# A change to a kernel

A Trainium2 kernel in raw Bass for eight cores. Each change is traced through the code before it is run; then its result is given, and at the end why.

## The inputs

From the reference program:

~~~python
kernel_name = 'mk_hybrid_d1_jaxref_1024_0c121e'
~~~

The reference program's inputs, by name, type and shape, before any split over the cores:

~~~text
L0_attn_a_x: float32 [8, 4096, 1024]
L0_attn_a_Wq: float32 [2048, 1024]
L0_attn_a_Wkv_down: float32 [64, 1024]
L0_attn_a_Wk_up: float32 [2048, 64]
L0_attn_a_Wv_up: float32 [2048, 64]
L0_attn_a_Wo: float32 [1024, 2048]
L0_attn_b_W_A: float32 [1024, 1024]
L0_attn_b_W_B: float32 [1024, 1024]
L0_attn_b_W_C: float32 [1024, 1024]
L0_ffn_signatures_raw: float32 [64, 1024]
L0_ffn_knot_values: float32 [8]
L0_ffn_temperature: float32 [1]
L0_ffn_compress_w1: float32 [1024, 256]
L0_ffn_compress_b1: float32 [256]
L0_ffn_compress_w2: float32 [256, 2]
L0_ffn_compress_b2: float32 [2]
L0_ffn_spline_w1: float32 [64, 2, 16]
L0_ffn_spline_b1: float32 [64, 16]
L0_ffn_spline_w2: float32 [64, 16, 1]
L0_ffn_spline_b2: float32 [64, 1]
L0_ffn_directions: float32 [64, 1024]
L0_ffn_norm_gamma: float32 [1024]
L0_ffn_norm_beta: float32 [1024]
L0_ffn_output_scale: float32 [1]
~~~

## The kernel

This version passes the check below. Parts that the changes do not touch are left out, as marked.

~~~python
import numpy as np
from contextlib import ExitStack
import concourse.bass as bass
import concourse.mybir as mybir
from concourse.bass_utils import run_bass_kernel_spmd
F32 = mybir.dt.float32
BF16 = mybir.dt.bfloat16
AF = mybir.ActivationFunctionType
ALU = mybir.AluOpType
AX = mybir.AxisListType
T = 4096
D = 1024
# ... lines 13 to 26 left out
def build_nc():
    nc = bass.Bass("TRN2", target_bir_lowering=False)
    I = {}
    def inp(name, shape, dt=F32):
        I[name] = nc.dram_tensor(name, shape, dt, kind="ExternalInput").ap()
# ... lines 32 to 44 left out
    xout = nc.dram_tensor("xout", [T, D], F32, kind="ExternalOutput").ap()
    xres = nc.dram_tensor("xres", [T, D], F32, kind="Internal").ap()
# ... lines 47 to 53 left out
    with ExitStack() as stack:
# ... lines 55 to 58 left out
        idn_b = sbt("idn_b", [128, 128], BF16)
# ... lines 60 to 81 left out
        mhalfv = sbt("mhalfv", [128, 2])
# ... lines 83 to 92 left out
        s1A, ssA, m2A, veA, rsA, nbA = [sbt(f"lnA{i}", [128, 2]) for i in range(6)]
        s1B, ssB, m2B, veB, rsB, muB = [sbt(f"lnB{i}", [128, 2]) for i in range(6)]
        s1C, ssC, m2C, veC, rsC, nbC = [sbt(f"lnC{i}", [128, 2]) for i in range(6)]
        cps = sbt("cps", [128, 4])
        cpt = sbt("cpt", [128, 4])
# ... lines 98 to 109 left out
        ohT = sbt("ohT", [64, 256], BF16)
        hm1 = sbt("hm1", [128, 32])
        hm2 = sbt("hm2", [128, 32])
        mgs = sbt("mgs", [128, 4])
        mag = sbt("mag", [128, 2])
        BIG1 = sbt("BIG1", [128, 32768], BF16)
        BIG2 = sbt("BIG2", [128, 32768], BF16)
        WA = sbt("WA", [128, 16384], BF16)
        SCR = sbt("SCR", [128, 6144])
        SCB = sbt("SCB", [128, 8192], BF16)
        psA = pst("psA", [128, 2048])
# ... lines 121 to 123 left out
        S = {n: stack.enter_context(nc.semaphore(n)) for n in SEMS}
# ... lines 125 to 228 left out
        OTp = BIG2[:, 4 * T:8 * T]
# ... lines 230 to 577 left out
        def pe_item(t, x, q):
# ... lines 579 to 607 left out
            else:
# ... lines 609 to 614 left out
                if r < 16:
                    hh, mc = divmod(r, 8)
# ... lines 617 to 721 left out
        def dve_item(v, x):
# ... lines 723 to 726 left out
            elif kind == "s":
# ... lines 728 to 731 left out
                if h:
                    v.wait_ge(S["fb_v"], x + 1)
                    v.scalar_tensor_tensor(JK[jn(a) % 2], VB, 1.0, VB, ALU.mult, ALU.mult,
                                           accum_out=spv[:, w:w + 1]).then_inc(S["sp_j"], 1)
# ... lines 736 to 740 left out
            else:
# ... lines 742 to 744 left out
                if r < 16:
                    hh, mc = divmod(r, 8)
                    dst = lev_out(l)[1][:, mc * 1024 + hh * 512:mc * 1024 + (hh + 1) * 512]
# ... lines 748 to 757 left out
        def dve_spec_dot(v, i, c):
# ... lines 759 to 761 left out
            v.scalar_tensor_tensor(JK[q % 2], WSP[w][:, c * 1024:(c + 1) * 1024], 1.0, VB, ALU.mult, ALU.mult,
                                   accum_out=uf[w][:, c:c + 1]).then_inc(S["sp_j"], 1)
        def dve_spec_u(v, i):
# ... lines 765 to 771 left out
            else:
                v.wait_ge(S[f"sp_u{w}"], NIT - 1)
                ubv = ub[w].rearrange("p (c m) -> p c m", c=8)[:, :, 0]
                v.scalar_tensor_tensor(uf[w][:, 0:8], ubv, 1.0, ubv, ALU.mult, ALU.mult,
                                       accum_out=spv[:, 4 + w:5 + w]).then_inc(S["sp_uu"], 1)
# ... lines 777 to 821 left out
        NG = 16
# ... lines 823 to 828 left out
        scs = SCBf[:, 3592:3736]
# ... lines 830 to 839 left out
        hsb = [WA[:, 11264:13312], WA[:, 13312:15360]]
# ... lines 841 to 845 left out
        R_c = SCR.bitcast(BF16)[:, 0:8192]
# ... lines 847 to 852 stand in the diff
        MI_b = psB_b[:, 0:1024]
# ... lines 854 to 856 left out
        def rs_tile(q, t):
            z = (2 * q + t) % SLOTS
            return SCR[:, z * 1024:(z + 1) * 1024]
# ... lines 860 to 866 left out
        def xnt(q, t):
            o = (2 * q + t) % 4 * 1024
            return XNB[:, o:o + 1024]
        def tr_bank(app, g, t, third):
            return TB[t]
        def sp_tail(y, app):
            src, dst = (I["x"], xres) if app == 0 else (xres, xout)
# ... lines 874 to 881 left out
            def store(g):
                q = app * NG + g
                for t in range(2):
                    y.wait_ge(S["z_v"], 4 * q + 2 * t + 2)
                    y.dma_start(out=dst[g * 256 + t * 128:g * 256 + (t + 1) * 128, :], in_=rs_tile(q, t)
                                ).then_inc(rs_sem(q, t, "st"), 16)
            if app == 0:
                y.wait_ge(S["pw_st"], 80)
                y.wait_ge(S["fb_p"], XU_LAST + 1)
# ... lines 891 to 897 stand in the diff
                if app == 0 and g == 2:
# ... lines 899 to 904 left out
        def pe_scores(t, app, g):
            q = app * NG + g
            if g == 0:
                t.wait_ge(S["cw_ld"], 16)
# ... lines 909 to 914 stand in the diff
                                   sigsT[:, fc * 72:(fc + 1) * 72], start=(fc == 0), stop=(fc == 7))
            ins.then_inc(S["sc_p"], 1)
# ... lines 917 to 924 stand in the diff
                                   xnT[:, fc * 256:(fc + 1) * 256], start=(fc == 0), stop=(fc == 7))
            ins.then_inc(S["cw_p"], 1)
# ... lines 927 to 933 stand in the diff
                                   cw2_b[:, 2 * mc:2 * mc + 2], start=(mc == 0), stop=(mc == 1))
            ins.then_inc(S["cp_p"], 1)
        def pe_oht(t, app, g):
            q = app * NG + g
            t.wait_ge(S["oo_v"], q + 1)
            t.wait_ge(S["cp_v"], q + 1)
            for a in range(2):
                ins = t.transpose(MI_b[0:64, 512 + a * 128:512 + (a + 1) * 128], oh_b[:, a * 64:(a + 1) * 64], idn_b[:])
            ins.then_inc(S["oh_p"], 1)
        def pe_spl(t, app, g):
# ... lines 944 to 947 left out
            for a in range(2):
                ins = t.matmul(MI[:, 384 + a * 64:384 + (a + 1) * 64], ohT[0:64, a * 128:(a + 1) * 128], spl_b[0:64, 0:64],
                               start=True, stop=True)
            for a in range(2):
                ins = t.matmul(MI[:, 148 + a:149 + a], ohT[0:64, a * 128:(a + 1) * 128], spl_b[0:64, 64:65],
                               start=True, stop=True)
            ins.then_inc(S["pm_p"], 1)
# ... lines 955 to 971 stand in the diff
                    t.wait_ge(S["t3_a"], 2 * (g - 2) + a + 1)
                elif app == 1 and g == 0:
                    t.wait_ge(S["t3_a"], 2 * NG)
                if q:
                    t.wait_ge(S["tr_a"], 2 * (q - 1) + a + 1)
                for fc in range(8):
                    ins = t.transpose(TB[a][:, fc * 128:(fc + 1) * 128], xnt(q, a)[:, fc * 128:(fc + 1) * 128], idn_b[:])
                ins.then_inc(S["tr_p"], 1)
# ... lines 980 to 988 left out
        SQ_AT = square_places()
        def act_sq(s, kind, q, a, src, acc):
            n = SQ_AT[kind, q, a]
            if n:
                s.wait_ge(S["sq_a"], n)
            s.activation(JKT, src, AF.Square, accum_out=acc[:, a:a + 1]).then_inc(S["sq_a"], 1)
        def act_sq_x2(s, app, g, a):
            q = app * NG + g
            s.wait_ge(S["x2_v"], 2 * q + a + 1)
            act_sq(s, "a", q, a, rs_tile(q, a), ssA)
        def act_sq_y(s, app, g, a):
            q = app * NG + g
            s.wait_ge(S["y_v"], 2 * q + a + 1)
            act_sq(s, "b", q, a, xnt(q, a), ssB)
        def act_sq_x3(s, g, a):
            s.wait_ge(S["z_v"], 4 * g + 2 * a + 2)
            act_sq(s, "c", g, a, rs_tile(g, a), ssC)
        def act_gelu(s, app, g):
            q = app * NG + g
            s.wait_ge(S["cw_p"], q + 1)
            if q:
                s.wait_ge(S["cp_p"], q)
            for mc in range(2):
                s.activation(hge[:, mc * 256:(mc + 1) * 256], CWB[:, mc * 256:(mc + 1) * 256], AF.Gelu,
# ... lines 1013 to 1022 stand in the diff
        def act_tanh_c(s, app, g):
# ... lines 1024 to 1027 left out
            s.activation(cpt[:], cps[:], AF.Tanh).then_inc(S["tc_a"], 1)
        def act_apply_a(s, app, g):
            q = app * NG + g
# ... lines 1031 to 1037 stand in the diff
                             bias=nbA[:, a:a + 1]).then_inc(S["la_a"], 1)
        def act_tr2(s, app, g):
            q = app * NG + g
            if q:
                s.wait_ge(S["sc_p"], q)
                s.wait_ge(S["cw_p"], q)
# ... lines 1044 to 1052 stand in the diff
                g.wait_ge(S["la_a"], 2 * q + a + 1)
                g.dma_start(out=rs_tile(q, a), in_=I["bet"], accum_op=ALU.add).then_inc(rs_sem(q, a, "be"), 16)
        def dve_ln(v, sem, n, s1, ss, m2, ve):
            v.tensor_tensor(m2[:], s1[:], s1[:], ALU.mult).then_inc(S[sem], 1)
            v.wait_ge(S[sem], n + 1)
            v.scalar_tensor_tensor(ve[:], ss[:], float(D), m2[:], ALU.mult, ALU.subtract).then_inc(S[sem], 1)
            v.wait_ge(S[sem], n + 2)
            v.tensor_scalar(ve[:], ve[:], 1.0 / (D * D), 1e-5, ALU.mult, ALU.add).then_inc(S[sem], 1)
        def dve_x2(v, app, g, a):
            q = app * NG + g
            v.wait_ge(rs_sem(q, a, "ld"), rs_cnt(q, a))
            v.wait_ge(S["wo_p"], 2 * q + a + 1)
# ... lines 1065 to 1071 stand in the diff
            v.wait_ge(S["sq_a"], SQ_AT["a", q, 1] + 1)
            v.wait_ge(S["x2_v"], 2 * q + 2)
            if q:
                v.wait_ge(S["la_a"], 2 * q)
            dve_ln(v, "la_v", 4 * q, s1A, ssA, m2A, veA)
        def dve_nba(v, app, g):
# ... lines 1078 to 1089 stand in the diff
            if q:
                v.wait_ge(S["tc_a"], q)
            v.tensor_tensor(cps[:], MI[:, 144:148], cb2_t[:], ALU.add).then_inc(S["cp_v"], 1)
        RT = 20
        def dve_calib(v, n, src, dst):
            rv = S["rt_v"]
            u = pcs.rearrange("p (s j) -> p s j", j=8)
            v.scalar_tensor_tensor(u, src.unsqueeze(2).to_broadcast([128, 16, 8]), 3.5,
                                   cj_t[:].unsqueeze(1).to_broadcast([128, 16, 8]), ALU.mult, ALU.add).then_inc(rv, 1)
            v.wait_ge(rv, n + 1)
            v.tensor_scalar(pcs[:], pcs[:], 0.0, 1.0, ALU.max, ALU.min).then_inc(rv, 1)
            v.wait_ge(rv, n + 2)
            v.tensor_tensor(u, u, dkn[:].unsqueeze(1).to_broadcast([128, 16, 8]), ALU.mult).then_inc(rv, 1)
            v.wait_ge(rv, n + 3)
            v.reduce_sum(dst, u, axis=AX.X).then_inc(rv, 1)
        def dve_first(v, n, src, dst):
            rv = S["rt_v"]
# ... lines 1107 to 1109 left out
            v.wait_ge(rv, n)
            v.reduce_max(mxs[:, 0:2], s3, axis=AX.X).then_inc(rv, 1)
            v.wait_ge(rv, n + 1)
# ... lines 1113 to 1116 left out
            v.reduce_max(mxs[:, 2:4], e3, axis=AX.X).then_inc(rv, 1)
            v.wait_ge(rv, n + 4)
            v.tensor_tensor(d3, e3, mxs[:, 2:4].unsqueeze(2).to_broadcast([128, 2, 8]), ALU.is_ge).then_inc(rv, 1)
        def dve_route0(v, app, g):
            q = app * NG + g
            v.wait_ge(S["th_a"], q + 1)
            if q:
                v.wait_ge(S["rt_v"], RT * q)
                v.wait_ge(S["oo_v"], q)
            dve_calib(v, RT * q, tcc[:], gts[:])
        def dve_route1(v, app, g):
            dve_first(v, RT * (app * NG + g) + 4, gts, ohc)
        def dve_route2(v, app, g):
            q = app * NG + g
            rv = S["rt_v"]
            n = RT * q
            th3 = thr.rearrange("p (a s) -> p a s", a=2)
            v.wait_ge(rv, n + 9)
            for a in range(2):
                o4 = ohc[:, a * 8:(a + 1) * 8].unsqueeze(2).to_broadcast([128, 8, 8])
                ins = v.tensor_tensor(prd[:, a * 64:(a + 1) * 64].rearrange("p (c l) -> p c l", c=8),
                                      th3[:, a, :].rearrange("p (c l) -> p c l", c=8), o4, ALU.mult)
            ins.then_inc(rv, 1)
# ... lines 1140 to 1149 stand in the diff
                v.wait_ge(S["oh_p"], q)
            for a in range(2):
                ins = v.tensor_tensor(oh_b[:, a * 64:(a + 1) * 64].rearrange("p (c l) -> p c l", c=8),
                                      ohc[:, a * 8:(a + 1) * 8].unsqueeze(2).to_broadcast([128, 8, 8]),
                                      ohl[:, a * 8:(a + 1) * 8].unsqueeze(1).to_broadcast([128, 8, 8]), ALU.mult)
            ins.then_inc(S["oo_v"], 1)
        def dve_oht(v, app, g):
            q = app * NG + g
            v.wait_ge(S["oh_p"], q + 1)
            if q:
                v.wait_ge(S["di_p"], 2 * q)
            v.tensor_copy(ohT[0:64, :], MI_b[0:64, 512:768]).then_inc(S["oh_v"], 1)
        def dve_mag(v, app, g):
            q = app * NG + g
# ... lines 1164 to 1186 stand in the diff
            v.tensor_scalar(mag[:], mgs[:, 2:4], oscb[:], None, ALU.mult).then_inc(mv, 1)
        def dve_y(v, app, g, a):
            q = app * NG + g
# ... lines 1190 to 1236 stand in the diff
            o = (mc % 2) * 256
            return t.matmul(SB[mc // 2 % 2][:, o:o + 256], idn_b[:], bblk(i)[:, mc * 256:(mc + 1) * 256],
                            start=True, stop=last)
# ... lines 1240 to 1247 stand in the diff
                t.wait_ge(S["p1_a"], 4 * i + u - 1)
            for m in range(2):
                mc = 2 * u + m
                ins = pe_add_b(t, i, mc, i == 0)
# ... lines 1252 to 1257 left out
        def act_p1(s, i, u):
            dst = H0.rearrange("p (f n) -> p f n", n=257)[:, 2 * u:2 * u + 2, 1:257] if i == NG - 1 else \
                hbuf[i % 2][:, u * 512:(u + 1) * 512].rearrange("p (f n) -> p f n", f=2)
            s.wait_ge(S["p1_p"], 4 * i + u + 1)
            s.activation(dst, SB[u % 2].rearrange("p (f n) -> p f n", f=2), AF.Identity,
                         scale=isig[:, 0:1]).then_inc(S["p1_a"], 1)
        def pe_xb(t, g, u):
            if g == 0 and u == 0:
                t.wait_ge(S["wb_ld"], 16)
                t.wait_ge(S["sg_v"], 4)
            if u == 0:
                t.wait_ge(S["t3_a"], 2 * g + 2)
            if u < 2 and g:
                t.wait_ge(S["p1_a"], 4 * (g - 1) + u + 3)
            if u >= 2:
                t.wait_ge(S["xb_a"], 4 * g + u - 1)
            for m in range(2):
                mc = 2 * u + m
                for kc in range(8):
                    ins = t.matmul(SB[u % 2][:, m * 256:(m + 1) * 256], WBT[:, kc * 1024 + mc * 128:kc * 1024 + (mc + 1) * 128],
# ... lines 1278 to 1283 stand in the diff
                for fc in range(8):
                    ins = t.transpose(TB[a][:, fc * 128:(fc + 1) * 128],
                                      X3N[:, a * 1024 + fc * 128:a * 1024 + (fc + 1) * 128], idn_b[:])
                ins.then_inc(S["t3_p"], 1)
        def ok(g):
            return 0 <= g < NG
        def pe_tail0(t):
            pe_sigma_c(t)
# ... lines 1292 to 1330 stand in the diff
                s.wait_ge(S["t3_p"], 2 * g)
            for a in range(2):
                s.activation(X3N[:, a * 1024:(a + 1) * 1024], rs_tile(g, a), AF.Identity, scale=rsC[:, a:a + 1],
                             bias=nbC[:, a:a + 1]).then_inc(S["lc_a"], 1)
        def act_tr3(s, g):
            if g:
                s.wait_ge(S["xb_p"], 4 * g)
            for a in range(2):
                s.wait_ge(S["t3_p"], 2 * g + a + 1)
                s.copy(f8(xn3T)[:, :, a * 128:(a + 1) * 128], f8(TB[a])).then_inc(S["t3_a"], 1)
        def act_xb(s, g, u):
            if g == 0 and u == 0:
                s.wait_ge(S["isq_v"], 4)
            if g == 12 and u == 0:
                s.wait_ge(S["wo_p"], 2 * 8)
            s.wait_ge(S["xb_p"], 4 * g + u + 1)
            s.activation(bblk(g)[:, u * 512:(u + 1) * 512], SB[u % 2], AF.Identity,
                         scale=sba).then_inc(S["xb_a"], 1)
        def act_tail0(s):
# ... lines 1350 to 1364 stand in the diff
                if ok(k + 1):
                    act_sq_x2(s, 0, k + 1, 0)
# ... lines 1367 to 1394 stand in the diff
            if g:
                v.wait_ge(S["lc_a"], 2 * g)
            dve_ln(v, "lc_v", 4 * g, s1C, ssC, m2C, veC)
        def dve_nbc(v, g):
            v.wait_ge(S["lc_g"], g + 1)
            v.scalar_tensor_tensor(nbC[:], s1C[:], -1.0 / D, rsC[:], ALU.mult, ALU.mult).then_inc(S["lc_v"], 1)
        def dve_tail0(v):
# ... lines 1402 to 1404 left out
            for k in range(-1, NG + 2):
# ... lines 1406 to 1416 stand in the diff
                if ok(k + 1):
# ... lines 1418 to 1442 stand in the diff
        def pool_tail0(g):
            g.wait_ge(S["at_pv"], NST * NKT)
            g.dma_start(out=cw1_b, in_=I["cw1"]).then_inc(S["cw_ld"], 16)
            g.dma_start(out=f8(ATr), in_=dram8(I["waT"])).then_inc(S["ar_ld"], 16)
# ... lines 1447 to 1456 stand in the diff
        Hv = [H0.rearrange("p (f n) -> p f n", n=257), H1.rearrange("p (f n) -> p f n", n=257)]
        KSW = [R_a, R_b, R_c, R_a]
        def pool_chunk(g):
# ... lines 1460 to 1467 left out
            g.wait_ge(S["z_v"], 4 * NG)
# ... lines 1469 to 1477 stand in the diff
                d = 1 << s
                ps = psA if s % 2 == 0 else psB
                t.wait_ge(S[f"ks_ld{s}"], 16)
                if s == 0:
                    t.wait_ge(S["p1_a"], 4 * NG)
                    t.wait_ge(S["y_v"], 2 * NG)
                    t.wait_ge(S["tr_a"], 2 * NG)
# ... lines 1485 to 1511 stand in the diff
                ps = psA if s % 2 == 0 else psB
                p8 = ps.rearrange("p (f n) -> p f n", f=8)
                src, dst = Hv[s % 2], Hv[(s + 1) % 2]
                if s:
                    v.wait_ge(S["ks_v"], 5 * s)
                else:
                    v.wait_ge(S["p1_a"], 4 * NG)
# ... lines 1519 to 1538 stand in the diff
            if u >= 2:
                t.wait_ge(S["st_a"], 4 * i + u - 1)
            for m in range(2):
                mc = 2 * u + m
                pe_add_b(t, i, mc, False)
# ... lines 1544 to 1548 left out
        def act_step(s, i, u):
            s.wait_ge(S["st_p"], 4 * i + u + 1)
            if u == 0 and i >= 2:
                s.wait_ge(S["wo_p"], 2 * (NG + i - 2) + 2)
            s.activation(hsb[i % 2][:, u * 512:(u + 1) * 512], SB[u % 2], AF.Identity,
                         scale=isig[:, 0:1]).then_inc(S["st_a"], 1)
        def pe_ys(t, g, a):
            q = NG + g
            if a == 0:
# ... lines 1558 to 1666 stand in the diff
        def _(t):
# ... lines 1668 to 1755 left out
~~~

## The check

Each version is built for the chip and then run in the instruction-level simulator with its race detector on. The run must end, and the outputs must be finite and agree with the reference within bounds. A version can fail by a data race, a semaphore race, a deadlock, NaN or inf, wrong values, a read of memory that it has not written, or a refusal by the build. The simulator fills memory that was never written with NaN and refuses most reads of bytes that still belong to an earlier tile.

## Change 1, to the kernel above

~~~diff
--- before.py
+++ after.py
@@ -847,6 +847,8 @@
         R_d = WA[:, 0:8192]
         CT = R_b
         Y = psA[:, 0:1024]
+        Y2 = psA[:, 1024:2048]
+        YT = [Y, Y2]
         TB = [psA_b[:, 2048:3072], psB_b[:, 1024:2048]]
         CWB = psA[:, 1536:2048]
         MI = psB[:, 0:512]
@@ -891,7 +893,7 @@
                 y.dma_start(out=gam_t, in_=I["gam"]).then_inc(S["gb_ld"], 16)
             else:
                 y.wait_ge(S["lc_a"], 2 * NG)
-                y.wait_ge(S["ks_p"], 3)
+                y.wait_ge(S["ks_p"], 12)
                 for z in range(SLOTS):
                     y.wait_ge(S[f"rs_st{z}"], 16 * len(range(z, 2 * NG, SLOTS)))
             for g in range(3):
@@ -909,6 +911,7 @@
             t.wait_ge(S["tr_a"], 2 * q + 2)
             if q:
                 t.wait_ge(S["m_v"], 8 * q)
+                t.wait_ge(S["th_a"], q)
             for a in range(2):
                 for fc in range(8):
                     ins = t.matmul(MI[:, a * 72:(a + 1) * 72], xnT[:, fc * 256 + a * 128:fc * 256 + (a + 1) * 128],
@@ -917,8 +920,10 @@
         def pe_cw(t, app, g):
             q = app * NG + g
             t.wait_ge(S["tr_a"], 2 * q + 2)
-            if q:
-                t.wait_ge(S["ge_a"], 2 * q)
+            if g + 1 < NG:
+                t.wait_ge(S["x2_v"], 2 * q + 4)
+            else:
+                t.wait_ge(S["y_v"], 2 * q)
             for mc in range(2):
                 for fc in range(8):
                     ins = t.matmul(CWB[:, mc * 256:(mc + 1) * 256], cw1_b[:, fc * 256 + mc * 128:fc * 256 + (mc + 1) * 128],
@@ -927,7 +932,6 @@
         def pe_comp(t, app, g):
             q = app * NG + g
             t.wait_ge(S["ge_a"], 2 * q + 2)
-            t.wait_ge(S["sc_v"], q + 1)
             for a in range(2):
                 for mc in range(2):
                     ins = t.matmul(MI[:, 144 + 2 * a:146 + 2 * a], hge[:, mc * 256 + a * 128:mc * 256 + (a + 1) * 128],
@@ -955,17 +959,23 @@
         def pe_dirs(t, app, g, a):
             q = app * NG + g
             if a:
-                t.wait_ge(S["y_v"], 2 * q + 1)
+                t.wait_ge(S["ge_a"], 2 * q + 2)
+                if g + 1 < NG:
+                    t.wait_ge(S["tr_a"], 2 * q + 3)
+                else:
+                    t.wait_ge(S["t3_a"], 2 * (NG - 1))
             elif g + 1 < NG:
-                t.wait_ge(S["x2_v"], 2 * q + 4)
+                t.wait_ge(S["x2_v"], 2 * q + 3)
             else:
                 t.wait_ge(S["y_v"], 2 * q)
             for n in range(2):
-                ins = t.matmul(Y[:, n * 512:(n + 1) * 512], ohT[0:64, a * 128:(a + 1) * 128],
+                ins = t.matmul(YT[a][:, n * 512:(n + 1) * 512], ohT[0:64, a * 128:(a + 1) * 128],
                                dirs_b[:, n * 512:(n + 1) * 512], start=True, stop=True)
             ins.then_inc(S["di_p"], 1)
         def pe_tr2(t, app, g):
             q = app * NG + g
+            if g >= 2:
+                t.wait_ge(S["y_v"], 2 * (q - 2) + 2)
             for a in range(2):
                 t.wait_ge(S["la_a"], 2 * q + a + 1)
                 if app == 0 and g >= 2:
@@ -1013,10 +1023,10 @@
                              bias=cb1_c[:, mc:mc + 1]).then_inc(S["ge_a"], 1)
         def act_tanh_s(s, app, g):
             q = app * NG + g
-            s.wait_ge(S["sc_v"], q + 1)
+            s.wait_ge(S["sc_p"], q + 1)
             if q:
                 s.wait_ge(S["rt_v"], RT * q)
-            sc3 = scs.rearrange("p (a s) -> p a s", a=2)
+            sc3 = MI[:, 0:144].rearrange("p (a s) -> p a s", a=2)
             s.activation(tcc.rearrange("p (a l) -> p a l", a=2), sc3[:, :, 64:72], AF.Tanh, scale=thsc[:])
             s.activation(thr.rearrange("p (a s) -> p a s", a=2), sc3[:, :, 0:64], AF.Tanh,
                          scale=thsc[:]).then_inc(S["th_a"], 1)
@@ -1031,7 +1041,7 @@
             s.wait_ge(S["la_v"], 4 * q + 4)
             for a in range(2):
                 if app == 1 and g == 0:
-                    s.wait_ge(S["sq_p"], NSEQ)
+                    s.wait_ge(S["sq_p"], 2 * NSEQ)
                 if 2 * q + a >= 4:
                     s.wait_ge(S["z_v"], 4 * (q - 2) + 2 * a + 1)
                 s.activation(xnt(q, a), rs_tile(q, a), AF.Identity, scale=rsA[:, a:a + 1],
@@ -1044,9 +1054,9 @@
             for a in range(2):
                 s.wait_ge(S["tr_p"], 2 * q + a + 1)
                 s.copy(f8(xnT)[:, :, a * 128:(a + 1) * 128], f8(TB[a])).then_inc(S["tr_a"], 1)
-        def pool_pow(g, sem_in, n, dst, src, sem_out):
+        def pool_rstd(g, sem_in, n, dst, src, w, sem_out):
             g.wait_ge(S[sem_in], n)
-            g.tensor_tensor(dst[:], src[:], mhalfv[:, 0:2], ALU.pow).then_inc(S[sem_out], 1)
+            g.tensor_tensor(dst, src, mhalfv[:, 0:w], ALU.pow).then_inc(S[sem_out], 1)
         def pool_beta(g, app, gg):
             q = app * NG + gg
             for a in range(2):
@@ -1065,7 +1075,7 @@
             if q and a == 0:
                 v.wait_ge(S["la_v"], 4 * q)
             scale = 1.0 if app == 0 else isig[:, 2:3]
-            v.scalar_tensor_tensor(rs_tile(q, a), Y, scale, rs_tile(q, a), ALU.mult, ALU.add,
+            v.scalar_tensor_tensor(rs_tile(q, a), YT[a], scale, rs_tile(q, a), ALU.mult, ALU.add,
                                    accum_out=s1A[:, a:a + 1]).then_inc(S["x2_v"], 1)
         def dve_lna(v, app, g):
             q = app * NG + g
@@ -1078,12 +1088,6 @@
             q = app * NG + g
             v.wait_ge(S["la_g"], q + 1)
             v.scalar_tensor_tensor(nbA[:], s1A[:], -1.0 / D, rsA[:], ALU.mult, ALU.mult).then_inc(S["la_v"], 1)
-        def dve_sc(v, app, g):
-            q = app * NG + g
-            v.wait_ge(S["sc_p"], q + 1)
-            if q:
-                v.wait_ge(S["th_a"], q)
-            v.tensor_copy(scs, MI[:, 0:144]).then_inc(S["sc_v"], 1)
         def dve_cp(v, app, g):
             q = app * NG + g
             v.wait_ge(S["cp_p"], q + 1)
@@ -1140,10 +1144,14 @@
             v.wait_ge(rv, n + 10)
             v.reduce_sum(tcl.rearrange("p (a l) -> p a l", a=2),
                          prd.rearrange("p (a c l) -> p a l c", a=2, c=8), axis=AX.X).then_inc(rv, 1)
-            v.wait_ge(rv, n + 11)
+        def dve_route3(v, app, g):
+            n = RT * (app * NG + g)
+            v.wait_ge(S["rt_v"], n + 11)
             dve_calib(v, n + 11, tcl[:], gts[:])
+        def dve_route4(v, app, g):
+            n = RT * (app * NG + g)
             dve_first(v, n + 15, gts, ohl)
-            v.wait_ge(rv, n + 20)
+            v.wait_ge(S["rt_v"], n + 20)
         def dve_onehot(v, app, g):
             q = app * NG + g
             if q:
@@ -1164,23 +1172,24 @@
             mv = S["m_v"]
             n = 8 * q
             pr = MI[:, 384:512].rearrange("p (a s) -> p a s", a=2)
-            c3 = cpt.rearrange("p (a i) -> p a i", a=2)
-            h1 = hm1.rearrange("p (a s) -> p a s", a=2)
-            h2 = hm2.rearrange("p (a s) -> p a s", a=2)
             v.wait_ge(S["pm_p"], q + 1)
             v.wait_ge(S["tc_a"], q + 1)
             if q:
                 v.wait_ge(S["y_v"], 2 * q)
+            h1 = hm1.rearrange("p (a s) -> p a s", a=2)
+            h2 = hm2.rearrange("p (a s) -> p a s", a=2)
+            c3 = cpt.rearrange("p (a i) -> p a i", a=2)
             v.tensor_tensor(h1, pr[:, :, 0:16], c3[:, :, 0:1].to_broadcast([128, 2, 16]), ALU.mult).then_inc(mv, 1)
-            v.tensor_tensor(h2, pr[:, :, 16:32], c3[:, :, 1:2].to_broadcast([128, 2, 16]), ALU.mult).then_inc(mv, 1)
-            v.wait_ge(mv, n + 2)
-            v.tensor_tensor(hm1[:], hm1[:], hm2[:], ALU.add).then_inc(mv, 1)
+            v.wait_ge(mv, n + 1)
+            for a in range(2):
+                v.scalar_tensor_tensor(h2[:, a, :], pr[:, a, 16:32], cpt[:, 2 * a + 1:2 * a + 2], h1[:, a, :],
+                                       ALU.mult, ALU.add).then_inc(mv, 1)
             v.wait_ge(mv, n + 3)
-            v.tensor_tensor(h1, h1, pr[:, :, 32:48], ALU.add).then_inc(mv, 1)
+            v.tensor_tensor(h1, h2, pr[:, :, 32:48], ALU.add).then_inc(mv, 1)
             v.wait_ge(mv, n + 4)
-            v.scalar_tensor_tensor(h2, h1, 0.0, pr[:, :, 48:64], ALU.max, ALU.mult).then_inc(mv, 1)
-            v.wait_ge(mv, n + 5)
-            v.reduce_sum(mgs[:, 0:2], h2, axis=AX.X).then_inc(mv, 1)
+            for a in range(2):
+                v.scalar_tensor_tensor(h2[:, a, :], h1[:, a, :], 0.0, pr[:, a, 48:64],
+                                       ALU.max, ALU.mult, accum_out=mgs[:, a:a + 1]).then_inc(mv, 1)
             v.wait_ge(mv, n + 6)
             v.tensor_tensor(mgs[:, 2:4], mgs[:, 0:2], MI[:, 148:150], ALU.add).then_inc(mv, 1)
             v.wait_ge(mv, n + 7)
@@ -1190,47 +1199,51 @@
             if a == 0:
                 v.wait_ge(S["m_v"], 8 * (q + 1))
                 if q:
-                    v.wait_ge(S["lb_v"], 4 * q)
+                    v.wait_ge(S["lb_v"], 8 * q)
             v.wait_ge(S["di_p"], 2 * q + a + 1)
             v.wait_ge(S["tr_p"], 2 * q + a + 1)
-            v.scalar_tensor_tensor(xnt(q, a), Y, mag[:, a:a + 1], xnt(q, a), ALU.mult, ALU.add,
+            v.scalar_tensor_tensor(xnt(q, a), YT[a], mag[:, a:a + 1], xnt(q, a), ALU.mult, ALU.add,
                                    accum_out=s1B[:, a:a + 1]).then_inc(S["y_v"], 1)
-        def dve_lnb(v, app, g):
-            q = app * NG + g
-            v.wait_ge(S["sq_a"], SQ_AT["b", q, 1] + 1)
-            v.wait_ge(S["y_v"], 2 * q + 2)
+        def dve_lnb(v, app, g, a):
+            q = app * NG + g
+            n = 8 * q + 4 * a
+            bv = S["lb_v"]
+            s1, ss, m2, ve, mu = (x[:, a:a + 1] for x in (s1B, ssB, m2B, veB, muB))
+            v.wait_ge(S["sq_a"], SQ_AT["b", q, a] + 1)
+            v.wait_ge(S["y_v"], 2 * q + a + 1)
             if q:
-                v.wait_ge(S["z_v"], 4 * q)
-            dve_ln(v, "lb_v", 4 * q, s1B, ssB, m2B, veB)
-            v.tensor_scalar(muB[:], s1B[:], 1.0 / D, None, ALU.mult).then_inc(S["lb_v"], 1)
+                v.wait_ge(S["z_v"], 4 * q - 2 + 2 * a)
+            v.tensor_tensor(m2, s1, s1, ALU.mult).then_inc(bv, 1)
+            v.tensor_scalar(mu, s1, 1.0 / D, None, ALU.mult).then_inc(bv, 1)
+            v.wait_ge(bv, n + 1)
+            v.scalar_tensor_tensor(ve, ss, float(D), m2, ALU.mult, ALU.subtract).then_inc(bv, 1)
+            v.wait_ge(bv, n + 3)
+            v.tensor_scalar(ve, ve, 1.0 / (D * D), 1e-5, ALU.mult, ALU.add).then_inc(bv, 1)
         def dve_z0(v, app, g, a):
             q = app * NG + g
-            if a == 0:
-                v.wait_ge(S["lb_v"], 4 * q + 4)
-                if app == 0 and g:
-                    v.wait_ge(S["lc_v"], 4 * g)
+            v.wait_ge(S["lb_v"], 8 * q + 4 * a + 2)
+            if a == 0 and app == 0 and g:
+                v.wait_ge(S["lc_v"], 4 * g)
             v.wait_ge(S["z_v"], 4 * q + 2 * a)
             v.scalar_tensor_tensor(tz, xnt(q, a), muB[:, a:a + 1], gam_t, ALU.subtract, ALU.mult).then_inc(S["z_v"], 1)
         def dve_z1(v, app, g, a):
             q = app * NG + g
             v.wait_ge(S["z_v"], 4 * q + 2 * a + 1)
-            v.wait_ge(S["lb_g"], q + 1)
+            v.wait_ge(S["lb_g"], 2 * q + a + 1)
             v.wait_ge(rs_sem(q, a, "be"), rs_cnt(q, a))
             v.scalar_tensor_tensor(rs_tile(q, a), tz, rsB[:, a:a + 1], rs_tile(q, a), ALU.mult, ALU.add,
                                    accum_out=s1C[:, a:a + 1]).then_inc(S["z_v"], 1)
         def pe_wo(t, g, a):
             if g % 2 == 0 and a == 0:
                 t.wait_ge(S["at_ov"], NOV * (2 * g + 4))
-            if a:
-                t.wait_ge(S["x2_v"], 2 * g + 1)
-            elif g >= 2:
-                t.wait_ge(S["y_v"], 2 * (g - 2) + 2)
+            if g >= 2:
+                t.wait_ge(S["y_v"], 2 * (g - 2) + 1 + a)
             elif g == 1:
-                t.wait_ge(S["x2_v"], 2)
+                t.wait_ge(S["x2_v"], 1 + a)
             for hp in range(4):
                 o = (g // 2 * 4 + hp) * 512 + (g % 2) * 256 + a * 128
                 for n in range(2):
-                    ins = t.matmul(Y[:, n * 512:(n + 1) * 512], OTp[:, o:o + 128],
+                    ins = t.matmul(YT[a][:, n * 512:(n + 1) * 512], OTp[:, o:o + 128],
                                    WVO[:, hp * 1024 + n * 512:hp * 1024 + (n + 1) * 512], start=(hp == 0), stop=(hp == 3))
             ins.then_inc(S["wo_p"], 1)
         def pe_add_b(t, i, mc, last):
@@ -1240,8 +1253,9 @@
         def pe_p1(t, i, u):
             if i == 1 and u == 0:
                 t.wait_ge(S["ar_ld"], 16)
+            if u < 2:
+                t.wait_ge(S["xb_a"], 4 * i + 3 + u)
             if u == 0:
-                t.wait_ge(S["xb_a"], 4 * (i + 1))
                 if i:
                     t.wait_ge(S["p1_a"], 4 * i)
             if u >= 2:
@@ -1278,6 +1292,8 @@
                                    xn3T[:, kc * 256:(kc + 1) * 256], start=(kc == 0), stop=(kc == 7))
             ins.then_inc(S["xb_p"], 1)
         def pe_tr3(t, g):
+            t.wait_ge(S["x2_v"], 2 * min(g + 2, NG - 1) + 2)
+            t.wait_ge(S["y_v"], 2 * g + 2)
             for a in range(2):
                 t.wait_ge(S["lc_a"], 2 * g + a + 1)
                 t.wait_ge(S["tr_a"], 2 * min(g + 1, NG - 1) + a + 1)
@@ -1292,39 +1308,34 @@
             for k in range(-1, NG + 2):
                 if ok(k):
                     pe_scores(t, 0, k)
-                if ok(k + 1):
-                    pe_wo(t, k + 1, 0)
                 if ok(k - 2):
                     pe_p1(t, k - 2, 0)
                     pe_p1(t, k - 2, 1)
+                if ok(k + 1):
+                    pe_wo(t, k + 1, 0)
+                    pe_wo(t, k + 1, 1)
+                if ok(k - 2):
                     pe_p1(t, k - 2, 2)
+                    pe_p1(t, k - 2, 3)
+                if ok(k - 1):
+                    pe_tr3(t, k - 1)
                 if ok(k):
                     pe_cw(t, 0, k)
-                if ok(k + 1):
-                    pe_wo(t, k + 1, 1)
-                if ok(k - 1):
-                    pe_tr3(t, k - 1)
-                if ok(k - 2):
-                    pe_p1(t, k - 2, 3)
                 if ok(k - 1):
                     pe_xb(t, k - 1, 0)
+                    pe_xb(t, k - 1, 1)
+                    pe_xb(t, k - 1, 2)
+                if ok(k):
+                    pe_oht(t, 0, k)
+                if ok(k + 1):
+                    pe_tr2(t, 0, k + 1)
                 if ok(k):
                     pe_comp(t, 0, k)
-                    pe_oht(t, 0, k)
-                if ok(k - 1):
-                    pe_xb(t, k - 1, 1)
-                if ok(k):
                     pe_spl(t, 0, k)
-                if ok(k - 1):
-                    pe_xb(t, k - 1, 2)
-                if ok(k + 1):
-                    pe_tr2(t, 0, k + 1)
-                if ok(k):
                     pe_dirs(t, 0, k, 0)
+                    pe_dirs(t, 0, k, 1)
                 if ok(k - 1):
                     pe_xb(t, k - 1, 3)
-                if ok(k):
-                    pe_dirs(t, 0, k, 1)
         def act_apply_c(s, g):
             s.wait_ge(S["lc_v"], 4 * g + 4)
             if g:
@@ -1350,15 +1361,17 @@
             s.wait_ge(S["fb_p"], XU_LAST + 1)
             s.wait_ge(S["pw_st"], 80)
             for k in range(-1, NG + 2):
+                if ok(k - 1):
+                    act_sq_y(s, 0, k - 1, 0)
                 if ok(k):
                     act_tanh_s(s, 0, k)
+                if ok(k - 1):
+                    act_sq_y(s, 0, k - 1, 1)
                 if ok(k - 2):
                     act_p1(s, k - 2, 0)
+                    act_p1(s, k - 2, 1)
                 if ok(k - 1):
                     act_sq_x3(s, k - 1, 0)
-                if ok(k - 2):
-                    act_p1(s, k - 2, 1)
-                if ok(k - 1):
                     act_sq_x3(s, k - 1, 1)
                 if ok(k - 2):
                     act_p1(s, k - 2, 2)
@@ -1367,28 +1380,25 @@
                 if ok(k - 1):
                     act_apply_c(s, k - 1)
                     act_tr3(s, k - 1)
-                if ok(k):
-                    act_gelu(s, 0, k)
-                if ok(k + 1):
-                    act_sq_x2(s, 0, k + 1, 1)
                 if ok(k - 2):
                     act_p1(s, k - 2, 3)
+                if ok(k + 1):
+                    act_sq_x2(s, 0, k + 1, 1)
+                if ok(k):
+                    act_gelu(s, 0, k)
                 if ok(k - 1):
                     act_xb(s, k - 1, 0)
+                    act_xb(s, k - 1, 1)
+                if ok(k + 1):
+                    act_apply_a(s, 0, k + 1)
+                if ok(k - 1):
+                    act_xb(s, k - 1, 2)
+                if ok(k + 1):
+                    act_tr2(s, 0, k + 1)
                 if ok(k):
                     act_tanh_c(s, 0, k)
-                if ok(k + 1):
-                    act_apply_a(s, 0, k + 1)
-                if ok(k - 1):
-                    act_xb(s, k - 1, 1)
-                    act_xb(s, k - 1, 2)
-                if ok(k + 1):
-                    act_tr2(s, 0, k + 1)
                 if ok(k - 1):
                     act_xb(s, k - 1, 3)
-                if ok(k):
-                    act_sq_y(s, 0, k, 0)
-                    act_sq_y(s, 0, k, 1)
         def dve_lnc(v, g):
             v.wait_ge(S["sq_a"], SQ_AT["c", g, 1] + 1)
             v.wait_ge(S["z_v"], 4 * g + 4)
@@ -1406,11 +1416,10 @@
                 if k == 0:
                     for j in range(10):
                         dve_norm(v, NST - 1, j)
-                if ok(k):
-                    dve_sc(v, 0, k)
-                if ok(k - 1):
-                    dve_lnb(v, 0, k - 1)
+                if ok(k - 1):
+                    dve_lnb(v, 0, k - 1, 0)
                     dve_z0(v, 0, k - 1, 0)
+                    dve_lnb(v, 0, k - 1, 1)
                     dve_z1(v, 0, k - 1, 0)
                     dve_z0(v, 0, k - 1, 1)
                     dve_z1(v, 0, k - 1, 1)
@@ -1418,25 +1427,22 @@
                     dve_x2(v, 0, k + 1, 0)
                 if ok(k - 1):
                     dve_lnc(v, k - 1)
+                    dve_nbc(v, k - 1)
+                if ok(k + 1):
+                    dve_x2(v, 0, k + 1, 1)
                 if ok(k):
                     dve_route0(v, 0, k)
-                if ok(k - 1):
-                    dve_nbc(v, k - 1)
-                if ok(k):
                     dve_route1(v, 0, k)
-                if ok(k + 1):
-                    dve_x2(v, 0, k + 1, 1)
-                if ok(k):
                     dve_route2(v, 0, k)
+                if ok(k + 1):
+                    dve_lna(v, 0, k + 1)
+                    dve_nba(v, 0, k + 1)
+                if ok(k):
+                    dve_route3(v, 0, k)
+                    dve_route4(v, 0, k)
                     dve_onehot(v, 0, k)
-                if ok(k + 1):
-                    dve_lna(v, 0, k + 1)
-                if ok(k):
+                    dve_oht(v, 0, k)
                     dve_cp(v, 0, k)
-                    dve_oht(v, 0, k)
-                if ok(k + 1):
-                    dve_nba(v, 0, k + 1)
-                if ok(k):
                     dve_mag(v, 0, k)
                     dve_y(v, 0, k, 0)
                     dve_y(v, 0, k, 1)
@@ -1447,10 +1453,11 @@
             pool_sigma_c(g)
             for k in range(-1, NG + 2):
                 if ok(k - 1):
-                    pool_pow(g, "lb_v", 4 * (k - 1) + 3, rsB, veB, "lb_g")
-                    pool_pow(g, "lc_v", 4 * (k - 1) + 3, rsC, veC, "lc_g")
-                if ok(k + 1):
-                    pool_pow(g, "la_v", 4 * (k + 1) + 3, rsA, veA, "la_g")
+                    pool_rstd(g, "lb_v", 8 * (k - 1) + 4, rsB[:, 0:1], veB[:, 0:1], 1, "lb_g")
+                    pool_rstd(g, "lb_v", 8 * (k - 1) + 8, rsB[:, 1:2], veB[:, 1:2], 1, "lb_g")
+                    pool_rstd(g, "lc_v", 4 * (k - 1) + 3, rsC[:], veC[:], 2, "lc_g")
+                if ok(k + 1):
+                    pool_rstd(g, "la_v", 4 * (k + 1) + 3, rsA[:], veA[:], 2, "la_g")
                     pool_beta(g, 0, k + 1)
         KSP = 4
         NSEQ = 15
@@ -1469,9 +1476,9 @@
             g.wait_ge(S["t3_p"], 2 * NG)
             g.dma_start(out=f8(R_d), in_=dram8(m256_d)).then_inc(S["ks_ld4"], 16)
             g.memset(Hv[0][:, :, 0:1], 0.0).then_inc(S["h0_g"], 1)
-            g.wait_ge(S["ks_p"], 1)
+            g.wait_ge(S["ks_p"], 4)
             g.dma_start(out=f8(R_a), in_=dram8(m128_d)).then_inc(S["ks_ld3"], 16)
-            g.wait_ge(S["ks_p"], 2)
+            g.wait_ge(S["ks_p"], 8)
             g.dma_start(out=f8(CT), in_=dram8(I["wcT"])).then_inc(S["ct_ld"], 16)
         def pe_chunk(t):
             for s in range(KSP):
@@ -1485,27 +1492,32 @@
                     t.wait_ge(S["t3_a"], 2 * NG)
                     t.wait_ge(S["ge_a"], 2 * NG)
                     t.wait_ge(S["xb_a"], 4 * NG)
-                else:
-                    t.wait_ge(S["ks_v"], 5 * s)
                 if s == 1:
                     t.wait_ge(S["m_v"], 8 * NG)
                 for mc in range(8):
                     for kc in range(8):
+                        if s and mc == 0 and kc % 2 == 0:
+                            t.wait_ge(S["ks_v"], 5 * s - 3 + kc // 2)
                         ins = t.matmul(ps[:, mc * 256:mc * 256 + 256 - d], KSW[s][:, kc * 1024 + mc * 128:kc * 1024 + (mc + 1) * 128],
                                        Hv[s % 2][:, kc, 1:257 - d], start=(kc == 0), stop=(kc == 7))
-                ins.then_inc(S["ks_p"], 1)
+                    if mc % 2:
+                        ins.then_inc(S["ks_p"], 1)
             t.wait_ge(S["ks_ld4"], 16)
             for j in range(1, NSEQ + 1):
-                if j == 1:
-                    t.wait_ge(S["ks_v"], 5 * KSP)
-                else:
-                    t.wait_ge(S["sq_v"], j - 1)
-                for mc in range(8):
-                    for kc in range(8):
-                        ins = t.matmul(psA[:, (j % 2) * 512 + mc * 16:(j % 2) * 512 + (mc + 1) * 16],
-                                       R_d[:, kc * 1024 + mc * 128:kc * 1024 + (mc + 1) * 128],
-                                       Hv[0][:, kc, 1 + 16 * (j - 1):1 + 16 * j], start=(kc == 0), stop=(kc == 7))
-                ins.then_inc(S["sq_p"], 1)
+                for mh, kh in ((0, 0), (1, 0), (0, 1), (1, 1)):
+                    if mh == 0:
+                        if j == 1:
+                            t.wait_ge(S["ks_v"], 5 * KSP - 2 + 2 * kh)
+                        else:
+                            t.wait_ge(S["sq_v"], 2 * (j - 1) - 1 + kh)
+                    o = (j % 2) * 1024 + mh * 512
+                    for mc in range(4):
+                        for kc in range(4 * kh, 4 * kh + 4):
+                            ins = t.matmul(psA[:, o + mc * 16:o + (mc + 1) * 16],
+                                           R_d[:, kc * 1024 + (4 * mh + mc) * 128:kc * 1024 + (4 * mh + mc + 1) * 128],
+                                           Hv[0][:, kc, 1 + 16 * (j - 1):1 + 16 * j], start=(mc == 0 and kc == 0), stop=(kc == 7))
+                    if kh:
+                        ins.then_inc(S["sq_p"], 1)
         def dve_chunk(v):
             for s in range(KSP):
                 d = 1 << s
@@ -1519,20 +1531,22 @@
                     v.wait_ge(S["xb_p"], 4 * NG)
                     v.wait_ge(S["z_v"], 4 * NG)
                 v.tensor_copy(dst[:, :, 1:1 + d], src[:, :, 1:1 + d]).then_inc(S["ks_v"], 1)
-                v.wait_ge(S["ks_p"], s + 1)
                 for c in range(4):
+                    v.wait_ge(S["ks_p"], 4 * s + c + 1)
                     v.tensor_tensor(dst[:, 2 * c:2 * c + 2, 1 + d:257], p8[:, 2 * c:2 * c + 2, 0:256 - d],
                                     src[:, 2 * c:2 * c + 2, 1 + d:257], ALU.add).then_inc(S["ks_v"], 1)
             for j in range(1, NSEQ + 1):
-                v.wait_ge(S["sq_p"], j)
                 if j == 1:
                     v.wait_ge(S["ks_v"], 5 * KSP)
-                hv = Hv[0][:, :, 1 + 16 * j:1 + 16 * (j + 1)]
-                v.tensor_tensor(hv, psA[:, (j % 2) * 512:(j % 2) * 512 + 128].rearrange("p (f n) -> p f n", f=8), hv,
-                                ALU.add).then_inc(S["sq_v"], 1)
+                for mh in range(2):
+                    o = (j % 2) * 1024 + mh * 512
+                    hv = Hv[0][:, 4 * mh:4 * mh + 4, 1 + 16 * j:1 + 16 * (j + 1)]
+                    v.wait_ge(S["sq_p"], 2 * j - 1 + mh)
+                    v.tensor_tensor(hv, psA[:, o:o + 64].rearrange("p (f n) -> p f n", f=4), hv,
+                                    ALU.add).then_inc(S["sq_v"], 1)
         def pe_step(t, i, u):
             if i == 0 and u == 0:
-                t.wait_ge(S["sq_v"], NSEQ)
+                t.wait_ge(S["sq_v"], 2 * NSEQ)
                 t.wait_ge(S["h0_g"], 1)
             if u == 0 and i:
                 t.wait_ge(S["st_a"], 4 * i)
@@ -1558,109 +1572,107 @@
                 t.wait_ge(S["st_a"], 4 * g + 4)
                 if g == 0:
                     t.wait_ge(S["ct_ld"], 16)
-            if a:
-                t.wait_ge(S["x2_v"], 2 * q + 1)
-            elif g >= 2:
-                t.wait_ge(S["y_v"], 2 * (q - 2) + 2)
+            if g >= 2:
+                t.wait_ge(S["y_v"], 2 * (q - 2) + 1 + a)
             elif g == 1:
-                t.wait_ge(S["x2_v"], 2 * q)
+                t.wait_ge(S["x2_v"], 2 * q - 1 + a)
             for n in range(2):
                 for kc in range(8):
-                    ins = t.matmul(Y[:, n * 512:(n + 1) * 512], hsb[g % 2][:, kc * 256 + a * 128:kc * 256 + (a + 1) * 128],
+                    ins = t.matmul(YT[a][:, n * 512:(n + 1) * 512], hsb[g % 2][:, kc * 256 + a * 128:kc * 256 + (a + 1) * 128],
                                    CT[:, kc * 1024 + n * 512:kc * 1024 + (n + 1) * 512], start=(kc == 0), stop=(kc == 7))
             ins.then_inc(S["wo_p"], 1)
         def pe_tail1(t):
             for k in range(-2, NG + 1):
                 if ok(k):
                     pe_scores(t, 1, k)
-                if ok(k + 1):
-                    pe_ys(t, k + 1, 0)
                 if ok(k + 2):
                     pe_step(t, k + 2, 0)
-                if ok(k + 1):
+                    pe_step(t, k + 2, 1)
+                if ok(k + 1):
+                    pe_ys(t, k + 1, 0)
                     pe_ys(t, k + 1, 1)
+                if ok(k + 2):
+                    pe_step(t, k + 2, 2)
                 if ok(k):
                     pe_cw(t, 1, k)
                 if ok(k + 2):
-                    pe_step(t, k + 2, 1)
-                    pe_step(t, k + 2, 2)
+                    pe_step(t, k + 2, 3)
+                if ok(k):
+                    pe_oht(t, 1, k)
+                if ok(k + 1):
+                    pe_tr2(t, 1, k + 1)
                 if ok(k):
                     pe_comp(t, 1, k)
-                    pe_oht(t, 1, k)
-                if ok(k + 2):
-                    pe_step(t, k + 2, 3)
-                if ok(k):
                     pe_spl(t, 1, k)
-                if ok(k + 1):
-                    pe_tr2(t, 1, k + 1)
-                if ok(k):
                     pe_dirs(t, 1, k, 0)
                     pe_dirs(t, 1, k, 1)
         def act_tail1(s):
             for k in range(-2, NG + 1):
                 if ok(k):
                     act_tanh_s(s, 1, k)
+                if ok(k - 1):
+                    act_sq_y(s, 1, k - 1, 0)
+                    act_sq_y(s, 1, k - 1, 1)
                 if ok(k + 2):
                     act_step(s, k + 2, 0)
+                    act_step(s, k + 2, 1)
                 if ok(k + 1):
                     act_sq_x2(s, 1, k + 1, 0)
+                if ok(k + 2):
+                    act_step(s, k + 2, 2)
+                if ok(k + 1):
                     act_sq_x2(s, 1, k + 1, 1)
                 if ok(k):
                     act_gelu(s, 1, k)
                 if ok(k + 2):
-                    act_step(s, k + 2, 1)
-                    act_step(s, k + 2, 2)
+                    act_step(s, k + 2, 3)
+                if ok(k + 1):
+                    act_apply_a(s, 1, k + 1)
+                    act_tr2(s, 1, k + 1)
                 if ok(k):
                     act_tanh_c(s, 1, k)
-                if ok(k + 1):
-                    act_apply_a(s, 1, k + 1)
-                if ok(k + 2):
-                    act_step(s, k + 2, 3)
-                if ok(k + 1):
-                    act_tr2(s, 1, k + 1)
-                if ok(k):
-                    act_sq_y(s, 1, k, 0)
-                    act_sq_y(s, 1, k, 1)
         def dve_tail1(v):
             for k in range(-2, NG + 1):
                 if ok(k):
-                    dve_sc(v, 1, k)
-                if ok(k - 1):
-                    dve_lnb(v, 1, k - 1)
+                    dve_route0(v, 1, k)
+                if ok(k - 1):
+                    dve_lnb(v, 1, k - 1, 0)
                     dve_z0(v, 1, k - 1, 0)
+                if ok(k):
+                    dve_route1(v, 1, k)
+                if ok(k + 1):
+                    dve_x2(v, 1, k + 1, 0)
+                if ok(k - 1):
                     dve_z1(v, 1, k - 1, 0)
-                if ok(k + 1):
-                    dve_x2(v, 1, k + 1, 0)
-                if ok(k):
-                    dve_route0(v, 1, k)
-                    dve_route1(v, 1, k)
+                    dve_lnb(v, 1, k - 1, 1)
                 if ok(k + 1):
                     dve_x2(v, 1, k + 1, 1)
+                if ok(k - 1):
+                    dve_z0(v, 1, k - 1, 1)
                 if ok(k):
                     dve_route2(v, 1, k)
+                if ok(k + 1):
+                    dve_lna(v, 1, k + 1)
+                    dve_nba(v, 1, k + 1)
+                if ok(k):
+                    dve_route3(v, 1, k)
+                    dve_route4(v, 1, k)
                     dve_onehot(v, 1, k)
-                if ok(k + 1):
-                    dve_lna(v, 1, k + 1)
+                    dve_oht(v, 1, k)
+                if ok(k - 1):
+                    dve_z1(v, 1, k - 1, 1)
                 if ok(k):
                     dve_cp(v, 1, k)
-                if ok(k - 1):
-                    dve_z0(v, 1, k - 1, 1)
-                if ok(k):
-                    dve_oht(v, 1, k)
-                if ok(k + 1):
-                    dve_nba(v, 1, k + 1)
-                if ok(k - 1):
-                    dve_z1(v, 1, k - 1, 1)
-                if ok(k):
                     dve_mag(v, 1, k)
                     dve_y(v, 1, k, 0)
                     dve_y(v, 1, k, 1)
         def pool_tail1(g):
             for k in range(-2, NG + 1):
                 if ok(k - 1):
-                    pool_pow(g, "lb_v", 4 * (NG + k - 1) + 3, rsB, veB, "lb_g")
-                if ok(k + 1):
-                    pool_pow(g, "la_v", 4 * (NG + k + 1) + 3, rsA, veA, "la_g")
+                    pool_rstd(g, "lb_v", 8 * (NG + k - 1) + 4, rsB[:, 0:1], veB[:, 0:1], 1, "lb_g")
+                    pool_rstd(g, "lb_v", 8 * (NG + k - 1) + 8, rsB[:, 1:2], veB[:, 1:2], 1, "lb_g")
+                if ok(k + 1):
+                    pool_rstd(g, "la_v", 4 * (NG + k + 1) + 3, rsA[:], veA[:], 2, "la_g")
                     pool_beta(g, 1, k + 1)
         block = stack.enter_context(nc.Block())
         @block.tensor
~~~

### Trace

1. The diff, in order.
   - Places: adds `Y2 = psA[:, 1024:2048]` and `YT = [Y, Y2]`.
   - `sp_tail`: `ks_p` target 3 becomes 12.
   - `pe_scores`: adds a wait `th_a >= q`.
   - `pe_cw`: the `ge_a` wait becomes `x2_v` or `y_v`.
   - `pe_comp`: drops the `sc_v` wait.
   - `pe_dirs`, `pe_wo`, `pe_ys`, `dve_x2`, `dve_y`: use `YT[a]`, the first three with new waits.
   - `pe_tr2`, `pe_tr3`: extra `x2_v`/`y_v` waits.
   - `act_tanh_s`: reads `MI` directly; `dve_sc` is removed.
   - `pool_pow` becomes `pool_rstd` with a width; `dve_lnb` is split per half, so `lb_v` runs 8 per group and `lb_g` 2.
   - `dve_route2` is split into route2, route3 and route4; `dve_mag` is recomposed.
   - Scan: `ks_p` is 4 per step, `sq_p`/`sq_v` 2 per j.
   - `pe_p1`: `xb_a` wait split.
   - All engine schedules of tail 0 and tail 1 are reordered.

2. PSUM places. `psA` has 2048 fp32 columns, so four banks of 512. `Y` is banks 0-1 and `Y2` banks 2-3. `TB[0] = psA_b[:, 2048:3072]` is fp32 columns 1024-1535, bank 2. `CWB` is bank 3. So `Y2` lies over `TB[0]` and `CWB`, and every change of owner needs an ordering.

3. Can `pe_wo(k+1, 1)` overwrite a live bank 2 or 3? For a middle trip k=5 it is `pe_wo(6, 1)`.
   - It waits `y_v >= 2*4+1+1 = 10`, so `dve_y(4, 1)` has read `Y2`.
   - Bank 2: `pe_scores(5)` ahead of it on PE waits `tr_a >= 12`, so the copies of `tr2(5)` are done.
   - Bank 3: `pe_dirs(4, 1)` waited `ge_a >= 10`, so gelu 4 is done.
   - These close the middle trip. For g=0 the earlier readers of banks 2-3 are in left-out attention code; not decided here.

4. Other owners of banks 2-3.
   - `pe_cw(5)` waits `x2_v >= 14`, so `dve_x2(6, 1)` has read `Y2`. The removed `ge_a >= 10` is still met through `pe_dirs(4, 1)`.
   - `pe_tr3(4)` waits `x2_v >= 2*6+2 = 14`, the same read.
   - `pe_dirs(5, 1)` waits `ge_a >= 12` and `tr_a >= 13`. The latter is the copy of `tr2(6)` half 0, and `tr2(6)` half 0 itself waits `t3_a >= 9`.
   - Last trip g=15: `t3_a >= 30` covers `tr3(14)`.
   The alias is covered in these trips.

5. Squares. `SQ_AT` comes from `square_places()`, whose body is left out. Old order on ACT: `x2(0)`, then `x2(1)`, `y(0)`, then `x3(0)`, `x2(2)`, `y(1)`. New order: `x2(0)`, `x2(1)`, then `y(0)`, `x3(0)`, `x2(2)`, then `y(1)`. The sequence is identical. In tail 1, old x2(k+1), y(k) against new y(k-1), x2(k+1) also gives one sequence. The counts stay true.

6. `lb_v` counts. `dve_lnb` half a issues four increments: m2, mu, ve, ve. `pool_rstd` waits 8q+4 and 8q+8; `dve_z0` waits 8q+4a+2, which covers mu when increments come in order. `dve_y` waits 8q. `mv`: 1 + 2 + 1 + 2 + 1 + 1 = 8, matching `8 * (q + 1)`.

7. Scan counts. `ks_p` rises after mc 1, 3, 5, 7, so 4 per step and 12 after step 2. That agrees with `ks_p >= 12`, and with 4 and 8 in `pool_chunk`. `sq_p` is 2 per j, so `2 * NSEQ` is right.

8. Reordered PE queue in tail 0, trip k=0. The new order is `pe_scores(0)`, `pe_wo(1, 0)`, `pe_wo(1, 1)`, `pe_cw(0)`, `pe_oht(0)`, `pe_tr2(1)`, `pe_comp(0)`, `pe_spl(0)`, `pe_dirs(0, ..)`. Formerly `pe_comp` stood before `pe_oht`. Does anything in `pe_oht` need `pe_comp`?
   - `pe_oht`, which no hunk touches, holds `t.wait_ge(S["oo_v"], q + 1)` and `t.wait_ge(S["cp_v"], q + 1)`.
   - For q=0 the second needs `cp_v >= 1`.
   - The printed producer is `dve_cp`: `v.tensor_tensor(cps[:], MI[:, 144:148], cb2_t[:], ALU.add).then_inc(S["cp_v"], 1)`.
   - `dve_cp` begins with `v.wait_ge(S["cp_p"], q + 1)`.
   - `cp_p` is raised at the end of `pe_comp`: `ins.then_inc(S["cp_p"], 1)`.
   - `pe_comp(0)` now stands behind `pe_oht(0)` on the same PE stream.

   The waits form a ring: PE at `pe_oht(0)` wants `cp_v`, DVE wants `cp_p`, and PE's `pe_comp(0)` is behind the wait. The Trainium skill says the only reordering on TensorE is pulling a weight load ahead of matmuls, while matmuls stay in program order. A waiting transpose is therefore not passed by the matmuls of `pe_comp`.

9. Does DVE offer another way out? Its new order at k=0 is route0 to route4 with `dve_lna(1)`, `dve_nba(1)` among them, then `dve_onehot(0)`, `dve_oht(0)`, `dve_cp(0)`. `dve_oht(0)` waits `oh_p >= 1`, raised only after the transposes of `pe_oht(0)`. So DVE also stops at `dve_oht(0)`, before `dve_cp(0)`. That is a second ring through the same wait. `oo_v` itself is reachable, so PE really arrives at the `cp_v` wait.

10. Could `cp_v` be raised by an unseen line? The old code counts exactly one per group, with `pe_oht` at q+1 against `dve_cp` once per q. An extra increment would have made that wait useless. Nothing printed suggests one.

11. Is PE able to get that far at k=0? `pe_scores(0)` needs `tr_a >= 2`, from `act_tr2(0)` at k=-1, fed by `apply_a(0)`. `pe_cw(0)` needs `x2_v >= 4`: `dve_x2(1, 0)` and `dve_x2(1, 1)` stand before `dve_route0(0)` and need only `wo_p` and the loads. They run, so `pe_cw(0)` runs and PE meets the ring.

12. Races met before that point. `act_tanh_s(0)` reads `MI`'s bank after `sc_p >= 1`, and PE's next write to that bank is `pe_oht(0)`, which never starts. `pe_comp` without `sc_v` would follow gelu, queued behind `tanh_s` on ACT, but it is never reached. The remaining earlier doubt is `pe_wo(0, 1)` on banks 2-3 against left-out attention readers, which the printed lines cannot decide.

13. Weighing. The ring through `cp_v` and `cp_p` is certain on every schedule in the first group of tail 0, and repeats in tail 1. Nothing printed fails earlier. The forecast is that the run should stop with PE at `pe_oht(0)` and DVE at `dve_oht(0)`.

Verdict before the run: it deadlocks (chance of passing: 3 in 100).

### Result

The version deadlocked.

~~~text
DeadlockException: Deadlock detected!
simulate(): machine quiescent with 5 timeline(s) still parked — deadlock:
  Core 0: DVE waits for PE, PE waits for DVE.
  Core 0: DVE is stuck at I-25370 (EventSemaphore, just before kernel.py:1169): oh_p (Sem154) is 0 and must be >= 1. PE I-9761 (Matmult, kernel.py:945) would add 1, but comes 2 instructions after I-9759, where PE is stuck; 31 more instructions would add to it.
  Core 0: PE is stuck at I-9759 (EventSemaphore, just before kernel.py:945): cp_v (Sem113) is 0 and must be >= 1. DVE I-25373 (TensorTensor, kernel.py:1096) would add 1, but comes 3 instructions after I-25370, where DVE is stuck; 31 more instructions would add to it.
  Core 0: PL is stuck at I-29840 (EventSemaphore, just before kernel.py:1059): lb_v (Sem147) is 0 and must be >= 4. DVE I-25398 (TensorTensor, kernel.py:1216) would add 1, but comes 28 instructions after I-25370, where DVE is stuck; 255 more instructions would add to it.
  Core 0: ACT is stuck at I-21546 (EventSemaphore, just before kernel.py:1056): tr_p (Sem212) is 2 and must be >= 3. PE I-9771 (Matmult, kernel.py:988) would add 1, but comes 12 instructions after I-9759, where PE is stuck; 61 more instructions would add to it.
  Core 0: SP is stuck at I-30292 (EventSemaphore, just before kernel.py:888): z_v (Sem235) is 0 and must be >= 2. DVE I-25406 (TensorScalarPtr, kernel.py:1228) would add 1, but comes 36 instructions after I-25370, where DVE is stuck; 127 more instructions would add to it.
~~~

## Trying a fix

Step 8's ring is the fault, with step 9's second ring: PE at I-9759 needs `cp_v` 1, DVE at I-25370 needs `oh_p` 1. The repair drops `pe_oht`'s `cp_v` wait, has `pe_comp` await `oh_v`, and `pe_spl` await `cp_v`, keeping the `MI` bank ordered.

~~~diff
--- before.py
+++ after.py
@@ -932,4 +932,5 @@
         def pe_comp(t, app, g):
             q = app * NG + g
+            t.wait_ge(S["oh_v"], q + 1)
             t.wait_ge(S["ge_a"], 2 * q + 2)
             for a in range(2):
@@ -941,9 +942,9 @@
             q = app * NG + g
             t.wait_ge(S["oo_v"], q + 1)
-            t.wait_ge(S["cp_v"], q + 1)
             for a in range(2):
                 ins = t.transpose(MI_b[0:64, 512 + a * 128:512 + (a + 1) * 128], oh_b[:, a * 64:(a + 1) * 64], idn_b[:])
             ins.then_inc(S["oh_p"], 1)
         def pe_spl(t, app, g):
+            t.wait_ge(S["cp_v"], app * NG + g + 1)
             q = app * NG + g
             t.wait_ge(S["oh_v"], q + 1)
~~~

PE and DVE now meet in one order in both tails: `pe_oht`, `dve_oht`, `pe_comp`, `dve_cp`, `pe_spl`. Through `oo_v`, the wait on `th_a` in `dve_route0` still orders the tanh reads of `MI` before the transposes. No count changes. The remaining risk is a fault that the early stop hid, such as `pe_wo(0, 1)` on banks 2-3 against left-out readers; the later waits recount cleanly. Chance of passing: 77 in 100.

The patched version stopped with an error in the simulator.

~~~text
RuntimeError: I-14209: start=False matmul into psA outside an open accumulation group in that PSUM bank (none started, already stopped, or the data belongs to another group): missing start=True?
~~~

### A second try, on top of the first

The first ring is gone: the run now passes it and meets a fault that it hid. I-14209 is a `start=False` matmul into `psA` outside an open group. Among the printed writers of `psA`, only the scan in `pe_chunk` fits. Change 1 sets `start` only at `mc == 0 and kc == 0`, one opening for four column blocks of a bank, but `stop=(kc == 7)` on each block. In the `kh` 1 pass `mc` 0 stops the group at `kc` 7, and `mc` 1 goes on at `kc` 4 with `start=False`. The `mc` 1 to 3 blocks also never open a group themselves. Each block needs its own opening, unbroken until its stop. Running `kc` 0 to 7 per block cures both; the half waits move to `kc` 0 and 4.

~~~diff
--- before.py
+++ after.py
@@ -1506,18 +1506,17 @@
             t.wait_ge(S["ks_ld4"], 16)
             for j in range(1, NSEQ + 1):
-                for mh, kh in ((0, 0), (1, 0), (0, 1), (1, 1)):
-                    if mh == 0:
-                        if j == 1:
-                            t.wait_ge(S["ks_v"], 5 * KSP - 2 + 2 * kh)
-                        else:
-                            t.wait_ge(S["sq_v"], 2 * (j - 1) - 1 + kh)
+                for mh in range(2):
                     o = (j % 2) * 1024 + mh * 512
                     for mc in range(4):
-                        for kc in range(4 * kh, 4 * kh + 4):
+                        for kc in range(8):
+                            if mh == 0 and mc == 0 and kc % 4 == 0:
+                                if j == 1:
+                                    t.wait_ge(S["ks_v"], 5 * KSP - 2 + kc // 2)
+                                else:
+                                    t.wait_ge(S["sq_v"], 2 * (j - 1) - 1 + kc // 4)
                             ins = t.matmul(psA[:, o + mc * 16:o + (mc + 1) * 16],
                                            R_d[:, kc * 1024 + (4 * mh + mc) * 128:kc * 1024 + (4 * mh + mc + 1) * 128],
-                                           Hv[0][:, kc, 1 + 16 * (j - 1):1 + 16 * j], start=(mc == 0 and kc == 0), stop=(kc == 7))
-                    if kh:
-                        ins.then_inc(S["sq_p"], 1)
+                                           Hv[0][:, kc, 1 + 16 * (j - 1):1 + 16 * j], start=(kc == 0), stop=(kc == 7))
+                    ins.then_inc(S["sq_p"], 1)
         def dve_chunk(v):
             for s in range(KSP):
~~~

Each block opens, accumulates and stops before the next begins, so a later opening clears only bits of finished sums. `sq_p` still rises twice per `j`, and the waits stay at 18 and 20 for `j` 1, then `2j - 3` and `2j - 2`. The first covers the bank's reads from `j - 2`. All of tail 1 is yet to run, with its own order and waits, which is the main remaining risk. Chance of passing: 83 in 100.

The patched version passed the check.

The run confirms that the version ends cleanly; it was not run on a chip. The flags' early `stop` and lone `start` were never tried apart. "Each block needs its own opening" is false: one `start` clears the bank's bits, and later columns overwrite. So for the chip the last patch mends no fault; it meets the simulator's rule and adds order: the `mh` 1 work on `kc` 0 to 3 no longer precedes the second half's wait. No other printed loop needs mending.

## Why change 1 failed

A wait must be fed by work that does not itself stand behind that wait, directly or through another engine, as each engine meets its waits in issue order. Before the change `pe_comp` preceded `pe_oht` and `dve_cp` preceded `dve_oht`, in both tails. The Trainium skill's hang page names an unsatisfiable set of semaphore waits as a usual cause, so a chip would hang too (not run).

The second rule is the simulator's: in this kernel a `start=False` matmul must fall in an open accumulation group of its bank. The old scan opened and stopped each block in one unbroken `kc` run. The Trainium skill's PSUM page gives the bits a different test: the first matmul clears them for the bank, a later one overwrites where they are clear, and the stop flag has no observable effect. By that rule the interleaved sums would come out right on a chip.

The trace in hindsight. The forecast was right, and step 9 decided it.

Step 8's "DVE wants `cp_p`" is false for this run: DVE is parked at `oh_p` >= 1 and never reaches that wait. Step 9 puts this right, though step 13 names the `cp_p` ring again; the ring reported runs through `cp_v` and `oh_p`.

Step 11's "need only `wo_p` and the loads" is false: `dve_x2(1, 0)` also waits `la_v` >= 4, which `dve_nba(0)` supplies at k=-1.

Step 1's "All engine schedules" is too wide: the PE, ACT and DVE calls are reordered, while Pool keeps its order of `lb`, `lc`, `la` and `pool_beta`, and no printed hunk reorders SP.

Step 7's scan counts hold, but it looked at the counts alone and passed over the `start` and `stop` flags, where the hidden second fault lay.

Step 10 inferred a single producer of `cp_v`. The message agrees: one add plus 31 more is 32, for two passes of 16 groups. The doubt about `pe_wo(0, 1)`, left open on unseen lines, did not show: the patched version passed with that call and its waits as the change wrote them.

To carry over. When calls are reordered within per-engine schedules, list each moved call's waits and find every producer's new place in its own engine's stream. Here both PE and DVE had put a consumer ahead of the call that feeds the other engine. When an accumulation loop is split or interleaved, trace its start and stop flags through the new order as well as its counts.
